# A change to a kernel

A Trainium2 kernel in raw Bass. Each change is traced through the code before it is run; then its result is given, and at the end why.

## The inputs

From the reference program:

~~~python
kernel_name = 'mk_perceiver_d1_seqx_r8_231b06'
~~~

The reference program's inputs, by name, type and shape:

~~~text
x: float32 [64, 64, 128]
ctx_1024: float32 [64, 128, 128]
mask_SxS2_bk1: bool [64, 128]
L0_xattn_Wq: float32 [128, 128]
L0_xattn_Wk: float32 [128, 128]
L0_xattn_Wv: float32 [128, 128]
L0_xattn_wq_h: float32 [128, 8]
L0_xattn_bq_h: float32 [8]
L0_xattn_wk_h: float32 [128, 8]
L0_xattn_bk_h: float32 [8]
L0_xattn_wv_h: float32 [128, 8]
L0_xattn_bv_h: float32 [8]
L0_xattn_Wo: float32 [128, 128]
L0_attn_Wq: float32 [128, 128]
L0_attn_bq: float32 [128]
L0_attn_Wk: float32 [2, 128, 128]
L0_attn_bk: float32 [2, 128]
L0_attn_Wv: float32 [2, 128, 128]
L0_attn_bv: float32 [2, 128]
L0_attn_Wo: float32 [128, 128]
L0_attn_bo: float32 [128]
L0_attn_ln_g: float32 [128]
L0_attn_ln_b: float32 [128]
L0_ffn_ln1_g: float32 [128]
L0_ffn_ln1_b: float32 [128]
L0_ffn_Wqkv: float32 [128, 384]
L0_ffn_Wproj: float32 [128, 128]
L0_ffn_ln2_g: float32 [128]
L0_ffn_ln2_b: float32 [128]
L0_ffn_Wgate: float32 [128, 8]
L0_ffn_W1: float32 [8, 128, 512]
L0_ffn_b1: float32 [8, 512]
L0_ffn_W2: float32 [8, 512, 128]
L0_ffn_b2: float32 [8, 128]
~~~

## The kernel

This version passes the check below. Parts that the changes do not touch are left out, as marked.

~~~python
from contextlib import ExitStack
import concourse.bass as bass
from concourse import mybir
ALU = mybir.AluOpType
ACT = mybir.ActivationFunctionType
F32 = mybir.dt.float32
BF16 = mybir.dt.bfloat16
U32 = mybir.dt.uint32
U8 = mybir.dt.uint8
X = mybir.AxisListType.X
P = 128
D = 128
B, S = 64, 64
KEYS = 128
H, HD = 16, 8
HH = H // 2
HH_DVE = 5
E, CAP = 8, 1024
FF = 512
FC = FF // P
U = 4
GROUPS = B * S // (U * P)
TB = 2
GB = U * TB
EPS = 1e-5
LN_STEPS = 2 * U + 1
SCALE = float(HD) ** -0.5
SLOTS = E * CAP
ZERO_STORES = 4
KV_BANK = (0, 1, 2, 0)
STATE_BANK = ((2, 0), (1, 0))
VW = HD + 1
C_IDENT = 0
C_COS = C_IDENT + P
C_SIN = C_COS + HD // 2
C_NSIN = C_SIN + HD // 2
C_BLOCK = C_NSIN + HD // 2
C_HEAD = C_BLOCK + D
C_RANK = C_HEAD + HH
C_EOFF = C_RANK + E
C_WIDTH = C_EOFF + E
L_IDENT = 0
L_TRI = L_IDENT + P
L_ONES = L_TRI + P
L_CAUSAL = L_ONES + P
L_WIDTH = L_CAUSAL + HH * S
def build_program(nc, t, out):
    xs = nc.dram_tensor("expert_in", [SLOTS, D], F32, kind="Internal").ap()
    ys = nc.dram_tensor("expert_out", [SLOTS, D], F32, kind="Internal").ap()
    x_groups = t["x"].rearrange("(g u w) s d -> g (w s) u d", u=U, w=TB)
    out_groups = out.rearrange("(g u w) s d -> g (w s) u d", u=U, w=TB)
    ctx_groups = t["ctx_1024"].rearrange("(g b) k d -> g k b d", b=GB)
    xs_rows = xs.rearrange("(e p r) d -> e p r d", e=E, p=P)
    ys_rows = ys.rearrange("(e p r) d -> e p r d", e=E, p=P)
    w1_rows = t["w1"]
    w2_rows = t["w2"].rearrange("e (c p) d -> e p c d", p=P)
    with ExitStack() as ctx:
        def sb(name, shape, dt=F32):
            return ctx.enter_context(nc.sbuf_tensor(name, shape, dt))
        names = """const_in weights_in zero_done prep prep_mm prep_cast presets prepared x_in ctx_in
            ln0 z0 z0T_mm ctxT_mm z0T ctxT q0_mm k0_mm v0_mm q0 k0 v0 s0_mm s0_step nmax0 p0 p0T_mm p0T o0_mm o0 y0_mm
            rsum0 x1 ln1 z1 z1T_mm z1T q1_mm q1 kv_mm kv state_mm state_half state o1_mm ln2 n1 n1T_mm n1T y1_mm x1c x2
            ln3 h h_T_mm hT qk_mm qk v_mm vx rope_a rope_b qkr qkT_mm qT kT kx kx_act
            s_mm smax ssub probs pT_mm pT pv_mm rsum attn attnT_mm attnT proj_mm z2 xp ln4 h2n h2g h2 h2T_mm h2T
            logit_mm route shift expd selected pos_mm slots scattered resid saved d_done
            w_in0 w_in1 rows_in0 rows_in1 tok_mm tok hid_mm hid exp_mm expert_out expert_stored
            root0 root1 root2 root3 root4 idx gathered0 gathered1 gather_free partial result result_stored""".split()
        s = {n: ctx.enter_context(nc.semaphore(n)) for n in names}
        cf = sb("const_f32", [P, C_WIDTH])
        cl = sb("const_bf16", [P, L_WIDTH], BF16)
        cl_f32 = sb("const_low_f32", [P, L_WIDTH])
        ident = cf[:, C_IDENT:C_IDENT + P]
# ... lines 73 to 76 left out
        head_mask = cf[:, C_HEAD:C_HEAD + HH]
        rank = cf[:, C_RANK:C_RANK + E]
        eoff = cf[:, C_EOFF:C_EOFF + E]
        ident_l = cl[:, L_IDENT:L_IDENT + P]
        tri_l = cl[:, L_TRI:L_TRI + P]
        ones_l = cl[:, L_ONES:L_ONES + P]
        causal_l = cl[:, L_CAUSAL:L_CAUSAL + HH * S]
# ... lines 84 to 108 left out
        g2 = sb("g2", [P, D])
        b2ln = sb("b2ln", [P, D])
        wgate = sb("wgate", [P, E])
        b1c = sb("b1c", [P, E * FC])
        b2 = sb("b2", [P, E, D])
        zeros = sb("zeros", [P, 2048])
        x_sb = sb("x_sb", [P, U, D])
        ctx_sb = sb("ctx_sb", [P, GB, D])
        ln_parts = sb("ln_parts", [P, 5, U, 6])
# ... lines 118 to 123 left out
        ctxT = sb("ctxT", [P, GB * KEYS])
# ... lines 125 to 128 left out
        smax0 = sb("smax0", [P, U])
        nmax0 = sb("nmax0", [P, U])
# ... lines 131 to 139 left out
        half_state = sb("half_state", [P, 2, TB, 2, D])
        state = sb("state", [P, 2, TB, 2, D])
        z2 = sb("z2", [P, U, D])
        h = sb("h", [P, U, D])
        hT = sb("hT", [P, U * P])
        qk = sb("qk", [P, U, 2 * D])
        rope_a = sb("rope_a", [P, U, 2 * D])
        rope_b = sb("rope_b", [P, U, 2 * D])
        qkr = sb("qkr", [P, U, 2 * D])
        vx = sb("vx", [P, GB, H // 2, 2, VW])
        qblk = sb("qblk", [P, U, 2, P])
# ... lines 151 to 153 left out
        probs = sb("probs", [P, 2, H * S])
        pT = sb("pT", [P, 2, H // 2, P])
        rsum = sb("rsum", [P, U, H])
        attn = sb("attn", [P, U, D])
        attnT = sb("attnT", [P, U * P])
        xp = sb("xp", [P, U, D])
        h2 = sb("h2", [P, U, D])
        h2T = sb("h2T", [P, U * P])
        lg = sb("lg", [P, 2, U, E])
        first = sb("first", [P, 2, U])
# ... lines 164 to 175 left out
        slot = sb("slot", [P, 6, 2, U])
        scatter_idx = sb("scatter_idx", [P, 2, U], U32)
        resid = sb("resid", [P, GROUPS, U, D])
        slots_all = sb("slots_all", [P, GROUPS, 2, U], U32)
        moments_all = sb("moments_all", [P, GROUPS, 2, U])
        gates_all = sb("gates_all", [P, GROUPS, 2, U])
        w1_sb = [sb(f"w1_sb{n}", [P, FF]) for n in range(2)]
        w2_sb = [sb(f"w2_sb{n}", [P, FC, D]) for n in range(2)]
        rows = [b[:, :, :].rearrange("p u (r d) -> p (u r) d", r=2) for b in (rope_a, rope_b)]
        tokT = sb("tokT", [P, 2, 512])
        hid = kx[:, :, :, :, :].rearrange("p (c v) h j k -> p c (v h) (j k)", c=2)
        y_sb = [kv[:, 2 * n:2 * n + 2, :].rearrange("p u (r d) -> p (u r) d", r=4) for n in range(2)]
        gather_idx = [sb(f"gather_idx{n}", [P, 2, U], U32) for n in range(2)]
        gathered = [b[:, :, :].rearrange("p (k v) (r d) -> p k (v r) d", k=2, r=2) for b in (qk, qkr)]
        bank = [ctx.enter_context(nc.psum_tensor(f"bank{n}", [P, 512], F32)) for n in range(8)]
        block = ctx.enter_context(nc.Block())
        def wait_apart(eng, sem, count):
            count = eng.compute_val(count)
            eng.wait_ge(s["weights_in"], 16 * len(LOADS))
            eng.wait_ge(sem, count)
        def wait_past(eng, sem, count):
            if not (isinstance(count, int) and count <= 0):
                eng.wait_ge(sem, count)
        def of_group(kept, g):
            return kept[:, bass.ds(g, 1), :, :].rearrange("p g a b -> p (g a) b")
        def pipeline(eng, iteration):
            iteration(0, None, None)
            iteration(1, 0, None)
            with eng.Fori(0, GROUPS - 2) as g:
                iteration(g + 2, g + 1, g)
            iteration(None, GROUPS - 1, GROUPS - 2)
            iteration(None, None, GROUPS - 1)
        def run(step, g, *more):
            if g is not None:
                step(g, *more)
        def over_tiles(ap, width):
            return ap.unsqueeze(1).broadcast_to([P, U, width])
        def per_tile(b):
            return b[:, :].rearrange("p (u n) -> p u n", u=U)
        LOADS = [(cf[:, :], t["const_f32"]), (cl_f32[:, :], t["const_low"]),
# ... lines 216 to 225 left out
        def _(sp):
            for dst, src in LOADS:
                sp.dma_start(dst, src).then_inc(s["weights_in"], 16)
            sp.dma_start(ctx_sb[:, :, :], ctx_groups[0]).then_inc(s["ctx_in"], 16)
            sp.dma_start(x_sb[:, :, :], x_groups[0]).then_inc(s["x_in"], 16)
            with sp.Fori(0, GROUPS - 1) as g:
                sp.wait_ge(s["ctxT_mm"], (g + 1) * 2)
                sp.dma_start(ctx_sb[:, :, :], ctx_groups[bass.ds(g + 1, 1)].rearrange("a k b d -> (a k) b d"))\
                    .then_inc(s["ctx_in"], 16)
                sp.wait_ge(s["x1"], (g + 1) * U)
                sp.dma_start(x_sb[:, :, :], x_groups[bass.ds(g + 1, 1)].rearrange("a k b d -> (a k) b d"))\
                    .then_inc(s["x_in"], 16)
            def load_expert(e, n, wait_rows=False):
                w_in, rows_in = (s["w_in0"], s["w_in1"])[n], (s["rows_in0"], s["rows_in1"])[n]
                sp.dma_start(w1_sb[n][:, :], w1_rows[bass.ds(e, 1)].rearrange("a p f -> (a p) f"))\
                    .then_inc(w_in, 16)
                sp.dma_start(w2_sb[n][:, :, :], w2_rows[bass.ds(e, 1)].rearrange("a p c d -> (a p) c d"))\
                    .then_inc(w_in, 16)
                sp.dma_start(rows[n], xs_rows[bass.ds(e, 1)].rearrange("a p r d -> (a p) r d"))\
                    .then_inc(rows_in, 16)
            def store_expert(e, n):
                sp.wait_ge(s["expert_out"], (e + 1) * 2)
                sp.dma_start(ys_rows[bass.ds(e, 1)].rearrange("a p r d -> (a p) r d"), y_sb[n])\
                    .then_inc(s["expert_stored"], 16)
                sp.wait_ge(s["expert_stored"], (e + 1) * 16)
            sp.wait_ge(s["scattered"], (GROUPS * U * 2 + ZERO_STORES) * 16)
            for n in range(2):
                load_expert(n, n)
            with sp.Fori(0, E // 2 - 1) as i:
                for n in range(2):
                    store_expert(i * 2 + n, n)
                    load_expert(i * 2 + (n + 2), n)
            for n in range(2):
                store_expert(E - 2 + n, n)
            with sp.Fori(0, GROUPS) as g:
                sp.wait_ge(s["result"], (g + 1) * U)
                sp.dma_start(out_groups[bass.ds(g, 1)].rearrange("a p u d -> (a p) u d"),
                             resid[:, bass.ds(g, 1), :, :].rearrange("p a u d -> p (a u) d"))\
                    .then_inc(s["result_stored"], 16)
            sp.wait_ge(s["result_stored"], GROUPS * 16)
        @block.gpsimd
        def _(pool):
            pool.memset(zeros[:, :], 0.0).then_inc(s["zero_done"], 1)
            pool.wait_ge(s["zero_done"], 1)
            for n in range(ZERO_STORES):
                pool.dma_start(xs.rearrange("(n p r) d -> n p (r d)", n=ZERO_STORES, p=P)[n], zeros[:, :])\
                    .then_inc(s["scattered"], 16)
            pool.memset(qblk[:, :, :, :], 0.0).then_inc(s["presets"], 1)
            pool.memset(vx[:, :, :, :, :], 0.0).then_inc(s["presets"], 1)
            pool.memset(count[:, :, :], 0.0).then_inc(s["presets"], 1)
            pool.memset(xp[:, :, :], 0.0).then_inc(s["resid"], 1)
            pool.memset(minus_half[:, :, :], -0.5).then_inc(s["presets"], 1)
            pool.wait_ge(s["presets"], 4)
            pool.memset(vx[0:S, :, :, 0, HD:VW], 1.0).then_inc(s["presets"], 1)
            pool.memset(vx[S:P, :, :, 1, HD:VW], 1.0).then_inc(s["presets"], 1)
            pool.wait_ge(s["weights_in"], 16 * len(LOADS))
            pool.wait_ge(s["prepared"], 1)
            pool.wait_ge(s["scattered"], ZERO_STORES * 16)
            def root(g, ln, steps, first, many, done):
                pool.wait_ge(ln, (g + 1) * steps)
                pool.tensor_tensor(rstd[:, first:first + many, :], var_eps[:, first:first + many, :],
                                   minus_half[:, 0:many, :], ALU.pow).then_inc(done, 1)
# ... lines 288 to 291 left out
            def b_rope(g):
                pool.wait_ge(s["qk"], (g + 1) * 2)
                halves = qk[:, :, :].rearrange("p u (c k f) -> p (u c) k f", k=2, f=4)
                crossed = rope_b[:, :, :].rearrange("p u (c k f) -> p (u c) k f", k=2, f=4)
                for k, table in ((0, nsin), (1, sin)):
                    pool.tensor_tensor(crossed[:, :, k, :], halves[:, :, 1 - k, :],
                                       table.unsqueeze(1).broadcast_to([P, U * 2 * H, 4]), ALU.mult)\
                        .then_inc(s["rope_b"], 1)
            def c_norm(g):
                pool.wait_ge(s["h2n"], (g + 1) * U)
                pool.tensor_tensor(h2[:, :, :], h2[:, :, :], over_tiles(g2[:, :], D), ALU.mult)\
                    .then_inc(s["h2g"], 1)
                pool.wait_ge(s["h2g"], g + 1)
                pool.tensor_tensor(h2[:, :, :], h2[:, :, :], over_tiles(b2ln[:, :], D), ALU.add)\
                    .then_inc(s["h2"], 1)
            def c_residual(g):
                pool.wait_ge(s["xp"], g + 1)
                pool.tensor_tensor(of_group(resid, g), of_group(resid, g), xp[:, :, :], ALU.add)\
                    .then_inc(s["resid"], 1)
            def c_scatter(g, k):
                if k == 0:
                    wait_apart(pool, s["slots"], g + 1)
                    pool.wait_ge(s["h2"], g + 1)
                for u in range(U):
                    pool.indirect_dma_start(
                        xs, bass.IndirectOffsetOnAxis(scatter_idx[:, k, u:u + 1], 0), h2[:, u, :], None,
                        bounds_check=SLOTS - 1, oob_is_err=False).then_inc(s["scattered"], 16)
            def iteration(a, b, c):
                run(root, a, s["ln0"], LN_STEPS, 0, 1, s["root0"])
                run(root, b, s["ln3"], LN_STEPS + 1, 3, 2, s["root3"])
                run(root, c, s["ln4"], LN_STEPS, 5, 1, s["root4"])
                run(b_rope, b)
                run(c_norm, c)
                run(c_residual, c)
                run(c_scatter, c, 0)
                run(root, a, s["ln1"], LN_STEPS, 1, 1, s["root1"])
                run(a_offset, a)
                run(c_scatter, c, 1)
                run(root, a, s["ln2"], LN_STEPS, 2, 1, s["root2"])
            pipeline(pool, iteration)
            pool.wait_ge(s["expert_stored"], E * 16)
            with pool.Fori(0, GROUPS // 2) as i:
                for n in range(2):
                    pool.wait_ge(s["gather_free"], i * 2 + (n + 1))
                    pool.tensor_copy(gather_idx[n][:, :, :],
                                     slots_all[:, bass.ds(i * 2 + n, 1), :, :].rearrange("p a k u -> p (a k) u"))\
                        .then_inc(s["idx"], 1)
                    wait_apart(pool, s["idx"], i * 2 + (n + 1))
                    for k in range(2):
                        for u in range(U):
                            pool.indirect_dma_start(
                                gathered[n][:, k, u, :], None, ys,
                                bass.IndirectOffsetOnAxis(gather_idx[n][:, k, u:u + 1], 0))\
                                .then_inc((s["gathered0"], s["gathered1"])[n], 16)
        @block.scalar
        def _(act):
            act.wait_ge(s["weights_in"], 16 * len(LOADS))
            act.wait_ge(s["prepared"], 1)
            act.wait_ge(s["presets"], 6)
            def a_context(g, n):
                act.wait_ge(s["ctxT_mm"], g * 2 + n + 1)
                act.activation(ctxT[:, n * 512:(n + 1) * 512], bank[n][:, :], ACT.Copy).then_inc(s["ctxT"], 1)
            def a_z0T(g):
                act.wait_ge(s["z0T_mm"], g + 1)
                act.activation(zT[:, :], bank[2][:, :], ACT.Copy).then_inc(s["z0T"], 1)
            def a_keys(g, n):
                act.wait_ge(s["k0_mm"], g * 2 + n + 1)
# ... lines 359 to 403 left out
            def b_exp(g, u):
                act.wait_ge(s["ssub"], g * U + u + 1)
                act.activation(probs[:, u % 2, :], probs[:, u % 2, :], ACT.Exp, scale=SCALE)\
                    .then_inc(s["probs"], 1)
            def b_probs_T(g, u, n):
                act.wait_ge(s["pT_mm"], (g * U + u) * 2 + n + 1)
                act.activation(pT[:, u % 2, 4 * n:4 * n + 4, :],
                               bank[5][:, :].rearrange("p (j t) -> p j t", j=4), ACT.Copy).then_inc(s["pT"], 1)
            def c_attnT(g):
                act.wait_ge(s["attnT_mm"], g + 1)
                act.activation(attnT[:, :], bank[7][:, :], ACT.Copy).then_inc(s["attnT"], 1)
            def c_h2T(g):
                act.wait_ge(s["h2T_mm"], g + 1)
                act.activation(h2T[:, :], bank[7][:, :], ACT.Copy).then_inc(s["h2T"], 1)
            def c_gates(g):
                act.wait_ge(s["expd"], g * 2 + 1)
                act.activation(expd[:, :, :], shifted[:, :, :], ACT.Exp).then_inc(s["expd"], 1)
            def iteration(a, b, c):
                run(a_context, a, 0)
                run(a_context, a, 1)
                run(c_attnT, c)
                run(a_z0T, a)
                run(b_hT, b)
                run(a_keys, a, 0)
                run(a_keys, a, 1)
                run(a_queries, a)
                run(c_h2T, c)
                run(b_qkT, b)
                run(b_keys, b, 0)
                run(b_keys, b, 1)
                run(a_softmax, a)
                run(a_p0T, a)
                run(c_gates, c)
                run(a_values, a)
                run(b_exp, b, 0)
                run(a_z1T, a)
                run(b_exp, b, 1)
                run(b_probs_T, b, 0, 0)
                run(b_probs_T, b, 0, 1)
                run(b_exp, b, 2)
                run(b_probs_T, b, 1, 0)
                run(a_q1, a)
                run(b_probs_T, b, 1, 1)
                run(b_exp, b, 3)
                run(b_probs_T, b, 2, 0)
                run(b_probs_T, b, 2, 1)
                run(b_probs_T, b, 3, 0)
                run(b_probs_T, b, 3, 1)
                run(a_n1T, a)
            pipeline(act, iteration)
            with act.Fori(0, E) as e:
                for c in range(2):
                    for f in range(FC):
                        wait_apart(act, s["hid_mm"], e * (2 * FC) + c * FC + f + 1)
                        act.activation(hid[:, c, f, :], bank[2 + f][:, :], ACT.Gelu,
                                       bias=b1c[:, bass.ds(e * FC + f, 1)]).then_inc(s["hid"], 1)
        @block.vector
        def _(dve):
            dve.wait_ge(s["weights_in"], 16 * len(LOADS))
            dve.tensor_reduce(wo_sum[:, :], wo_heads[:, :, :].rearrange("p h d -> p d h"), X, ALU.add)\
                .then_inc(s["prep"], 1)
            dve.tensor_copy(cl[:, :], cl_f32[:, :]).then_inc(s["prep_cast"], 1)
            dve.tensor_copy(fill[:, :], mask_u8[:, :]).then_inc(s["prep_cast"], 1)
            dve.wait_ge(s["prep_cast"], 2)
            dve.tensor_scalar(keep[:, :], fill[:, :], -1.0, 1.0, ALU.mult, ALU.add).then_inc(s["prep_cast"], 1)
            dve.wait_ge(s["prep_cast"], 3)
            dve.tensor_scalar(fill[:, :], fill[:, :], -1e9 / SCALE, None, ALU.mult).then_inc(s["prep"], 1)
            dve.tensor_tensor(wq1[:, :], wq1[:, :], ident, ALU.add).then_inc(s["prep"], 1)
            for k in range(4):
                dve.tensor_tensor(wkv[:, k * D:(k + 1) * D], wkv[:, k * D:(k + 1) * D], ident, ALU.add)\
                    .then_inc(s["prep_cast"], 1)
            dve.tensor_scalar(wo1_g[:, :], wo1[:, :], cols[:, 0:1], None, ALU.mult).then_inc(s["prep"], 1)
            dve.tensor_scalar(wqkv_g[:, :], wqkv[:, :], cols[:, 2:3], None, ALU.mult).then_inc(s["prep"], 1)
            for n in range(2):
                dve.tensor_scalar(bcols[:, n, :], ident, 0.0, cols[:, 2 * n + 1:2 * n + 2], ALU.mult, ALU.add)\
                    .then_inc(s["prep_cast"], 1)
            dve.wait_ge(s["prep_mm"], 1)
            dve.tensor_copy(xw[:, :, :], bank[0][:, 0:3 * HD].rearrange("p (c d) -> p c d", c=3))\
                .then_inc(s["prep"], 1)
            dve.tensor_copy(bqk[:, :], bank[1][:, 0:2 * D]).then_inc(s["prep"], 1)
            dve.tensor_copy(bv[0:S, :], bank[1][0:S, 2 * D:2 * D + D // 2]).then_inc(s["prep_cast"], 1)
            dve.tensor_copy(bv[S:P, :], bank[1][S:P, 2 * D + D // 2:3 * D]).then_inc(s["prep"], 1)
            dve.wait_ge(s["prep_cast"], 10)
            dve.tensor_tensor(c1[:, :], bank[2][:, 0:D], bo1[:, :], ALU.add).then_inc(s["prep"], 1)
            dve.wait_ge(s["prep"], 9)
            dve.memset(smax0[:, :], 0.0).then_inc(s["d_done"], 1)
            dve.memset(rsum0[:, :], 0.0).then_inc(s["prepared"], 1)
            dve.memset(nmax0[:, :], 0.0).then_inc(s["gather_free"], 2)
            dve.wait_ge(s["presets"], 6)
            def stats(g, n, sem, src, steps=LN_STEPS):
                at = 5 if n == 4 else n
                for u in range(U):
                    dve.bn_stats(ln_parts[:, n, u, :], src(u)).then_inc(sem, 1)
                wait_apart(dve, sem, g * steps + U)
                for u in range(U):
                    dve.bn_aggr(mv[:, n, u, :], ln_parts[:, n, u, :]).then_inc(sem, 1)
                dve.wait_ge(sem, g * steps + 2 * U)
                dve.tensor_scalar(var_eps[:, at, :], mv[:, n, :, 1], EPS, None, ALU.add).then_inc(sem, 1)
            def normalise(dst, n, k, src, sem):
                for u in range(U):
                    dve.tensor_scalar(dst[:, u, :], src(u), mv[:, n, u, 0:1], rstd[:, k, u:u + 1],
                                      ALU.subtract, ALU.mult).then_inc(sem, 1)
            def x2_tile(g, u):
                return resid[:, bass.ds(g, 1), u, :].rearrange("p a d -> p (a d)")
# ... lines 508 to 527 left out
                dve.tensor_scalar(nmax0[:, :], smax0[:, :], -SCALE, None, ALU.mult).then_inc(s["nmax0"], 1)
# ... lines 529 to 601 left out
                dve.tensor_tensor(qkr[:, :, :], rope_a[:, :, :], rope_b[:, :, :], ALU.add).then_inc(s["qkr"], 1)
# ... lines 603 to 644 left out
            def c_xp(g):
                dve.wait_ge(s["proj_mm"], g + 1)
                dve.wait_ge(s["resid"], g + 1)
                dve.wait_ge(s["z2"], (g + 1) * U)
                dve.tensor_tensor(xp[:, :, :], per_tile(bank[7]), z2[:, :, :], ALU.add).then_inc(s["xp"], 1)
                dve.wait_ge(s["xp"], g + 1)
                stats(g, 4, s["ln4"], lambda u: xp[:, u, :])
            def c_norm(g):
                dve.wait_ge(s["root4"], g + 1)
                dve.wait_ge(s["scattered"], g * (U * 2 * 16) + ZERO_STORES * 16)
                normalise(h2, 4, 5, lambda u: xp[:, u, :], s["h2n"])
            route_steps = 25
            step = [0]
            def link(g, ins):
                step[0] += 1
                ins.then_inc(s["route"], 1)
                dve.wait_ge(s["route"], g * route_steps + step[0])
            def over_experts(ap):
                return ap.unsqueeze(2).broadcast_to([P, U, E])
            def c_select(g):
# ... lines 665 to 682 left out
            def c_slots(g):
# ... lines 684 to 697 left out
                                          ALU.mult, ALU.add))
                link(g, dve.tensor_tensor(slot[:, 4, :, :], slot[:, 2, :, :], slot[:, 3, :, :], ALU.add))
                dve.tensor_copy(scatter_idx[:, :, :], slot[:, 4, :, :]).then_inc(s["slots"], 1)
                dve.tensor_copy(of_group(slots_all, g), slot[:, 2, :, :])
                dve.wait_ge(s["expd"], (g + 1) * 2)
                link(g, dve.tensor_reduce(esum[:, :], expd[:, :, 0:E], X, ALU.add))
                link(g, dve.reciprocal(gate[:, 0, :], esum[:, :]))
# ... lines 705 to 708 left out
            def iteration(a, b, c):
                run(b_stats, b)
                run(a_stats0, a)
                run(c_z2, c)
                run(b_norm, b)
                run(a_norm0, a)
                run(c_xp, c)
                run(b_qk, b, 0)
                run(b_qk, b, 1)
                run(b_rope, b)
                run(c_norm, c)
                run(b_values, b)
                run(b_rope_sum, b)
                run(a_v0, a)
                run(a_softmax, a)
                run(b_keys, b, 0)
                run(b_keys, b, 1)
                run(c_select, c)
                run(a_rsum0, a)
                run(c_slots, c)
                run(b_shift, b, 0)
                run(a_x1, a)
                run(a_norm1, a)
                run(b_shift, b, 1)
                run(a_kv, a, 0)
                run(b_shift, b, 2)
                run(a_kv, a, 1)
                run(b_attention, b, 0)
                run(a_kv, a, 2)
                run(a_kv, a, 3)
                run(b_attention, b, 1)
                run(b_shift, b, 3)
                run(a_state, a, 0)
                run(a_state, a, 1)
                run(b_attention, b, 2)
                run(a_stats2, a)
                run(b_attention, b, 3)
                run(a_norm2, a)
                run(a_x2, a)
            pipeline(dve, iteration)
            with dve.Fori(0, E // 2) as i:
                for n in range(2):
                    for c in range(2):
                        dve.wait_ge(s["tok_mm"], i * 4 + (2 * n + c + 1))
                        dve.tensor_copy(tokT[:, c, :], bank[c][:, :]).then_inc(s["tok"], 1)
                    for c in range(2):
                        dve.wait_ge(s["exp_mm"], i * 4 + (2 * n + c + 1))
                        dve.tensor_tensor(y_sb[n][:, 4 * c:4 * c + 4, :], per_tile(bank[6 + c]),
                                          b2[:, bass.ds(i * 2 + n, 1), :].broadcast_to([P, 4, D]), ALU.add)\
                            .then_inc(s["expert_out"], 1)
            with dve.Fori(0, GROUPS // 2) as i:
                for n in range(2):
                    dve.wait_ge((s["gathered0"], s["gathered1"])[n], (i + 1) * (U * 2 * 16))
                    for k in range(2):
                        for u in range(U):
                            acc = resid[:, bass.ds(i * 2 + n, 1), u, :].rearrange("p a d -> p (a d)")
                            if k == 1:
                                dve.wait_ge(s["partial"], i * (2 * U) + (n * U + u + 1))
                            ins = dve.scalar_tensor_tensor(
                                out=acc, in0=gathered[n][:, k, u, :],
                                scalar=gates_all[:, bass.ds(i * 2 + n, 1), k, u:u + 1].rearrange("p a u -> p (a u)"),
                                in1=acc, op0=ALU.mult, op1=ALU.add)
                            ins.then_inc(s["partial"] if k == 0 else s["result"], 1)
                    dve.wait_ge(s["result"], i * (2 * U) + (n + 1) * U)
                    dve.memset(smax0[:, :], 0.0).then_inc(s["gather_free"], 1)
        @block.tensor
        def _(pe):
            pe.wait_ge(s["weights_in"], 16 * len(LOADS))
            for k in range(3):
                pe.matmul(bank[0][:, k * HD:(k + 1) * HD], xw_T[:, k, :], xw_h[:, k, :], start=True, stop=True)
            pe.wait_ge(s["prep_cast"], 9)
            pe.matmul(bank[1][:, 0:3 * D], bcols[:, 1, :], wqkv[:, :], start=True, stop=True)
            pe.matmul(bank[2][:, 0:D], bcols[:, 0, :], wo1[:, :], start=True, stop=True).then_inc(s["prep_mm"], 1)
            pe.wait_ge(s["prepared"], 1)
            pe.wait_ge(s["presets"], 6)
            def transposes(dst, src, sem, ready, counts):
                for u in range(U):
# ... lines 786 to 794 left out
            def a_z0T(g):
                transposes(bank[2], z, s["z0T_mm"], s["z0"], g * U)
# ... lines 797 to 817 left out
            def a_p0T(g):
                transposes(bank[2], p0, s["p0T_mm"], s["p0"], g * U)
# ... lines 820 to 832 left out
            def a_z1T(g):
                transposes(bank[2], z, s["z1T_mm"], s["z1"], g * U)
# ... lines 835 to 868 left out
            def a_n1T(g):
                transposes(bank[1], z, s["n1T_mm"], s["n1"], g * U)
# ... lines 871 to 942 left out
            def c_h2T(g):
                pe.wait_ge(s["h2"], g + 1)
                for u in range(U):
                    mm = pe.transpose(bank[7][:, u * P:(u + 1) * P], h2[:, u, :], ident)
                mm.then_inc(s["h2T_mm"], 1)
# ... lines 948 to 964 left out
            def iteration(a, b, c):
                run(a_context, a, 0)
                run(a_context, a, 1)
                run(c_attnT, c)
                run(c_project, c)
                run(a_z0T, a)
                run(a_keys, a, 0)
                run(a_keys, a, 1)
                run(b_hT, b)
                run(b_qk, b, 0)
                run(b_qk, b, 1)
                run(b_values, b)
                run(a_queries, a)
                run(a_v0, a)
                run(c_h2T, c)
                run(c_logits, c)
                run(a_scores, a)
                run(b_qkT, b)
                run(a_p0T, a)
                run(a_values, a)
                run(c_count, c)
                run(b_scores, b, 0)
                run(a_y0, a)
                run(a_z1T, a)
                run(b_scores, b, 1)
                run(b_probs_T, b, 0, 0)
                run(a_kv, a, 0)
                run(b_probs_T, b, 0, 1)
                run(a_kv, a, 1)
                run(b_scores, b, 2)
                run(b_attend, b, 0)
                run(a_kv, a, 2)
                run(b_probs_T, b, 1, 0)
                run(a_kv, a, 3)
                run(b_probs_T, b, 1, 1)
                run(a_q1, a)
                run(b_scores, b, 3)
                run(b_attend, b, 1)
                run(a_states, a, 0)
                run(b_probs_T, b, 2, 0)
                run(b_probs_T, b, 2, 1)
                run(a_states, a, 1)
                run(b_attend, b, 2)
                run(b_probs_T, b, 3, 0)
                run(a_read_states, a)
                run(b_probs_T, b, 3, 1)
                run(b_attend, b, 3)
                run(a_n1T, a)
                run(a_y1, a)
            pipeline(pe, iteration)
            with pe.Fori(0, E // 2) as i:
                for n in range(2):
                    pe.wait_ge((s["w_in0"], s["w_in1"])[n], (i + 1) * 32)
                    pe.wait_ge((s["rows_in0"], s["rows_in1"])[n], (i + 1) * 16)
                    for c in range(2):
                        for r in range(4):
                            mm = pe.transpose(bank[c][:, r * P:(r + 1) * P], rows[n][:, 4 * c + r, :], ident)
                        mm.then_inc(s["tok_mm"], 1)
                    for c in range(2):
                        pe.wait_ge(s["tok"], i * 4 + (2 * n + c + 1))
# ... lines 1025 to 1036 left out
def constants():
# ... lines 1038 to 1047 left out
    f[:, C_HEAD:C_HEAD + HH] = (p[:, None] // HD) % HH == np.arange(HH)[None, :]
    f[:, C_RANK:C_RANK + E] = E - np.arange(E)
    f[:, C_EOFF:C_EOFF + E] = np.arange(E) * CAP - 1
    b = np.zeros((P, L_WIDTH), np.float32)
    b[:, L_IDENT:L_IDENT + P] = np.eye(P)
    b[:, L_TRI:L_TRI + P] = p[:, None] <= p[None, :]
    b[:, L_ONES:L_ONES + P] = 1.0
# ... lines 1055 to 1057 left out
def kernel(**inputs):
# ... lines 1059 to 1097 left out
    t = {
        n: nc.dram_tensor("in_" + n, list(v.shape), mybir.dt.from_np(v.dtype), kind="ExternalInput").ap()
        for n, v in arrays.items()}
    out = nc.dram_tensor("out", [B, S, D], F32, kind="ExternalOutput").ap()
# ... lines 1102 to 1105 left out
~~~

## The check

Each version is built for the chip and then run in the instruction-level simulator with its race detector on. The run must end, and the outputs must be finite and agree with the reference within bounds. A version can fail by a data race, a semaphore race, a deadlock, NaN or inf, wrong values, a read of memory that it has not written, or a refusal by the build. The simulator fills memory that was never written with NaN and refuses most reads of bytes that still belong to an earlier tile.

## Change 1, to the kernel above

~~~diff
--- before.py
+++ after.py
@@ -26,7 +26,10 @@
 LN_STEPS = 2 * U + 1
 SCALE = float(HD) ** -0.5
 SLOTS = E * CAP
+TOKENS = B * S
 ZERO_STORES = 4
+ROW = D + 1
+EMPTY = 65536.0
 KV_BANK = (0, 1, 2, 0)
 STATE_BANK = ((2, 0), (1, 0))
 VW = HD + 1
@@ -38,33 +41,36 @@
 C_HEAD = C_BLOCK + D
 C_RANK = C_HEAD + HH
 C_EOFF = C_RANK + E
-C_WIDTH = C_EOFF + E
+C_ROWID = C_EOFF + E
+C_WIDTH = C_ROWID + 2 * U
 L_IDENT = 0
 L_TRI = L_IDENT + P
 L_ONES = L_TRI + P
 L_CAUSAL = L_ONES + P
 L_WIDTH = L_CAUSAL + HH * S
 def build_program(nc, t, out):
-    xs = nc.dram_tensor("expert_in", [SLOTS, D], F32, kind="Internal").ap()
-    ys = nc.dram_tensor("expert_out", [SLOTS, D], F32, kind="Internal").ap()
+    xs = nc.dram_tensor("expert_in", [SLOTS, ROW], F32, kind="Internal").ap()
+    contributions = nc.dram_tensor("contributions", [2 * TOKENS, D], F32, kind="Internal").ap()
+    contributions_of = contributions.rearrange("(k g p u) d -> g p k u d", k=2, g=GROUPS, p=P)
     x_groups = t["x"].rearrange("(g u w) s d -> g (w s) u d", u=U, w=TB)
     out_groups = out.rearrange("(g u w) s d -> g (w s) u d", u=U, w=TB)
     ctx_groups = t["ctx_1024"].rearrange("(g b) k d -> g k b d", b=GB)
     xs_rows = xs.rearrange("(e p r) d -> e p r d", e=E, p=P)
-    ys_rows = ys.rearrange("(e p r) d -> e p r d", e=E, p=P)
     w1_rows = t["w1"]
     w2_rows = t["w2"].rearrange("e (c p) d -> e p c d", p=P)
     with ExitStack() as ctx:
         def sb(name, shape, dt=F32):
             return ctx.enter_context(nc.sbuf_tensor(name, shape, dt))
-        names = """const_in weights_in zero_done prep prep_mm prep_cast presets prepared x_in ctx_in
+        names = """const_in weights_in prep prep_mm prep_cast presets prepared x_in ctx_in
             ln0 z0 z0T_mm ctxT_mm z0T ctxT q0_mm k0_mm v0_mm q0 k0 v0 s0_mm s0_step nmax0 p0 p0T_mm p0T o0_mm o0 y0_mm
             rsum0 x1 ln1 z1 z1T_mm z1T q1_mm q1 kv_mm kv state_mm state_half state o1_mm ln2 n1 n1T_mm n1T y1_mm x1c x2
             ln3 h h_T_mm hT qk_mm qk v_mm vx rope_a rope_b qkr qkT_mm qT kT kx kx_act
             s_mm smax ssub probs pT_mm pT pv_mm rsum attn attnT_mm attnT proj_mm z2 xp ln4 h2n h2g h2 h2T_mm h2T
             logit_mm route shift expd selected pos_mm slots scattered resid saved d_done
             w_in0 w_in1 rows_in0 rows_in1 tok_mm tok hid_mm hid exp_mm expert_out expert_stored
-            root0 root1 root2 root3 root4 idx gathered0 gathered1 gather_free partial result result_stored""".split()
+            root0 root1 root2 root3 root4 blank_done row_id h2_twin y_idx
+            contributed0 contributed1 partial result result_stored""".split()
+        names += [f"joined{g}" for g in range(GROUPS)]
         s = {n: ctx.enter_context(nc.semaphore(n)) for n in names}
         cf = sb("const_f32", [P, C_WIDTH])
         cl = sb("const_bf16", [P, L_WIDTH], BF16)
@@ -77,6 +83,7 @@
         head_mask = cf[:, C_HEAD:C_HEAD + HH]
         rank = cf[:, C_RANK:C_RANK + E]
         eoff = cf[:, C_EOFF:C_EOFF + E]
+        row_id0 = cf[:, C_ROWID:C_ROWID + 2 * U].rearrange("p (k u) -> p k u", k=2)
         ident_l = cl[:, L_IDENT:L_IDENT + P]
         tri_l = cl[:, L_TRI:L_TRI + P]
         ones_l = cl[:, L_ONES:L_ONES + P]
@@ -111,7 +118,7 @@
         wgate = sb("wgate", [P, E])
         b1c = sb("b1c", [P, E * FC])
         b2 = sb("b2", [P, E, D])
-        zeros = sb("zeros", [P, 2048])
+        blank = sb("blank", [P, 8, ROW])
         x_sb = sb("x_sb", [P, U, D])
         ctx_sb = sb("ctx_sb", [P, GB, D])
         ln_parts = sb("ln_parts", [P, 5, U, 6])
@@ -143,8 +150,9 @@
         h = sb("h", [P, U, D])
         hT = sb("hT", [P, U * P])
         qk = sb("qk", [P, U, 2 * D])
-        rope_a = sb("rope_a", [P, U, 2 * D])
-        rope_b = sb("rope_b", [P, U, 2 * D])
+        rope_space = [sb(f"rope_space{n}", [P, 8, ROW]) for n in range(2)]
+        rope_a, rope_b = [b[:, :, :].rearrange("p r d -> p (r d)")[:, 0:U * 2 * D]
+                          .rearrange("p (u c) -> p u c", u=U) for b in rope_space]
         qkr = sb("qkr", [P, U, 2 * D])
         vx = sb("vx", [P, GB, H // 2, 2, VW])
         qblk = sb("qblk", [P, U, 2, P])
@@ -157,7 +165,9 @@
         attn = sb("attn", [P, U, D])
         attnT = sb("attnT", [P, U * P])
         xp = sb("xp", [P, U, D])
-        h2 = sb("h2", [P, U, D])
+        h2_rows = sb("h2_rows", [P, 2, U, ROW])
+        h2 = h2_rows[:, 0, :, 0:D]
+        row_id = h2_rows[:, :, :, D]
         h2T = sb("h2T", [P, U * P])
         lg = sb("lg", [P, 2, U, E])
         first = sb("first", [P, 2, U])
@@ -176,17 +186,20 @@
         slot = sb("slot", [P, 6, 2, U])
         scatter_idx = sb("scatter_idx", [P, 2, U], U32)
         resid = sb("resid", [P, GROUPS, U, D])
-        slots_all = sb("slots_all", [P, GROUPS, 2, U], U32)
         moments_all = sb("moments_all", [P, GROUPS, 2, U])
         gates_all = sb("gates_all", [P, GROUPS, 2, U])
         w1_sb = [sb(f"w1_sb{n}", [P, FF]) for n in range(2)]
         w2_sb = [sb(f"w2_sb{n}", [P, FC, D]) for n in range(2)]
-        rows = [b[:, :, :].rearrange("p u (r d) -> p (u r) d", r=2) for b in (rope_a, rope_b)]
+        rows = rope_space
         tokT = sb("tokT", [P, 2, 512])
         hid = kx[:, :, :, :, :].rearrange("p (c v) h j k -> p c (v h) (j k)", c=2)
         y_sb = [kv[:, 2 * n:2 * n + 2, :].rearrange("p u (r d) -> p (u r) d", r=4) for n in range(2)]
-        gather_idx = [sb(f"gather_idx{n}", [P, 2, U], U32) for n in range(2)]
-        gathered = [b[:, :, :].rearrange("p (k v) (r d) -> p k (v r) d", k=2, r=2) for b in (qk, qkr)]
+        y_idx = [sb(f"y_idx{n}", [P, 8], U32) for n in range(2)]
+        joined = [b[:, :, :].rearrange("p (k v) (r d) -> p k (v r) d", k=2, r=2) for b in (qk, qkr)]
+        joined += [b[:, :, :].rearrange("p (k u) d -> p k u d", k=2) for b in (ctx_sb,)]
+        joined += [ctxT[:, :].rearrange("p (k u d) -> p k u d", k=2, u=U)]
+        joined += [b[:, :, :, :, :].rearrange("p k b u d -> p k (b u) d") for b in (half_state, state)]
+        joined += [probs[:, n, :].rearrange("p (k u d) -> p k u d", k=2, u=U) for n in range(2)]
         bank = [ctx.enter_context(nc.psum_tensor(f"bank{n}", [P, 512], F32)) for n in range(8)]
         block = ctx.enter_context(nc.Block())
         def wait_apart(eng, sem, count):
@@ -235,41 +248,36 @@
                 sp.wait_ge(s["x1"], (g + 1) * U)
                 sp.dma_start(x_sb[:, :, :], x_groups[bass.ds(g + 1, 1)].rearrange("a k b d -> (a k) b d"))\
                     .then_inc(s["x_in"], 16)
-            def load_expert(e, n, wait_rows=False):
-                w_in, rows_in = (s["w_in0"], s["w_in1"])[n], (s["rows_in0"], s["rows_in1"])[n]
+            def load_rows(e, n):
+                sp.dma_start(rows[n][:, :, :], xs_rows[bass.ds(e, 1)].rearrange("a p r d -> (a p) r d"))\
+                    .then_inc((s["rows_in0"], s["rows_in1"])[n], 16)
+            def load_weights(e, n):
+                w_in = (s["w_in0"], s["w_in1"])[n]
                 sp.dma_start(w1_sb[n][:, :], w1_rows[bass.ds(e, 1)].rearrange("a p f -> (a p) f"))\
                     .then_inc(w_in, 16)
                 sp.dma_start(w2_sb[n][:, :, :], w2_rows[bass.ds(e, 1)].rearrange("a p c d -> (a p) c d"))\
                     .then_inc(w_in, 16)
-                sp.dma_start(rows[n], xs_rows[bass.ds(e, 1)].rearrange("a p r d -> (a p) r d"))\
-                    .then_inc(rows_in, 16)
-            def store_expert(e, n):
-                sp.wait_ge(s["expert_out"], (e + 1) * 2)
-                sp.dma_start(ys_rows[bass.ds(e, 1)].rearrange("a p r d -> (a p) r d"), y_sb[n])\
-                    .then_inc(s["expert_stored"], 16)
-                sp.wait_ge(s["expert_stored"], (e + 1) * 16)
+            for n in range(2):
+                load_weights(n, n)
             sp.wait_ge(s["scattered"], (GROUPS * U * 2 + ZERO_STORES) * 16)
             for n in range(2):
-                load_expert(n, n)
+                load_rows(n, n)
             with sp.Fori(0, E // 2 - 1) as i:
                 for n in range(2):
-                    store_expert(i * 2 + n, n)
-                    load_expert(i * 2 + (n + 2), n)
+                    sp.wait_ge(s["tok_mm"], i * 4 + (2 * n + 2))
+                    sp.wait_ge(s["y_idx"], i * 2 + (n + 1))
+                    load_rows(i * 2 + (n + 2), n)
+                    sp.wait_ge(s["exp_mm"], i * 4 + (2 * n + 2))
+                    load_weights(i * 2 + (n + 2), n)
             for n in range(2):
-                store_expert(E - 2 + n, n)
-            with sp.Fori(0, GROUPS) as g:
-                sp.wait_ge(s["result"], (g + 1) * U)
-                sp.dma_start(out_groups[bass.ds(g, 1)].rearrange("a p u d -> (a p) u d"),
-                             resid[:, bass.ds(g, 1), :, :].rearrange("p a u d -> p (a u) d"))\
-                    .then_inc(s["result_stored"], 16)
-            sp.wait_ge(s["result_stored"], GROUPS * 16)
+                sp.wait_ge(s[f"contributed{n}"], (GROUPS + SLOTS // P // 2) * 16)
+            for g in range(GROUPS):
+                sp.dma_start(joined[g], contributions_of[g]).then_inc(s[f"joined{g}"], 16)
         @block.gpsimd
         def _(pool):
-            pool.memset(zeros[:, :], 0.0).then_inc(s["zero_done"], 1)
-            pool.wait_ge(s["zero_done"], 1)
-            for n in range(ZERO_STORES):
-                pool.dma_start(xs.rearrange("(n p r) d -> n p (r d)", n=ZERO_STORES, p=P)[n], zeros[:, :])\
-                    .then_inc(s["scattered"], 16)
+            pool.memset(blank[:, :, :], 0.0).then_inc(s["blank_done"], 1)
+            pool.wait_ge(s["blank_done"], 1)
+            pool.memset(blank[:, :, D:ROW], EMPTY).then_inc(s["blank_done"], 1)
             pool.memset(qblk[:, :, :, :], 0.0).then_inc(s["presets"], 1)
             pool.memset(vx[:, :, :, :, :], 0.0).then_inc(s["presets"], 1)
             pool.memset(count[:, :, :], 0.0).then_inc(s["presets"], 1)
@@ -279,6 +287,11 @@
             pool.memset(vx[0:S, :, :, 0, HD:VW], 1.0).then_inc(s["presets"], 1)
             pool.memset(vx[S:P, :, :, 1, HD:VW], 1.0).then_inc(s["presets"], 1)
             pool.wait_ge(s["weights_in"], 16 * len(LOADS))
+            pool.wait_ge(s["blank_done"], 2)
+            for n in range(ZERO_STORES):
+                pool.dma_start(xs.rearrange("(n p a r) d -> n p a r d", n=ZERO_STORES, p=P, r=8)[n],
+                               blank[:, :, :].unsqueeze(1).broadcast_to([P, SLOTS // (ZERO_STORES * P * 8), 8, ROW]))\
+                    .then_inc(s["scattered"], 16)
             pool.wait_ge(s["prepared"], 1)
             pool.wait_ge(s["scattered"], ZERO_STORES * 16)
             def root(g, ln, steps, first, many, done):
@@ -299,11 +312,13 @@
                         .then_inc(s["rope_b"], 1)
             def c_norm(g):
                 pool.wait_ge(s["h2n"], (g + 1) * U)
-                pool.tensor_tensor(h2[:, :, :], h2[:, :, :], over_tiles(g2[:, :], D), ALU.mult)\
-                    .then_inc(s["h2g"], 1)
+                pool.tensor_tensor(h2, h2, over_tiles(g2[:, :], D), ALU.mult).then_inc(s["h2g"], 1)
                 pool.wait_ge(s["h2g"], g + 1)
-                pool.tensor_tensor(h2[:, :, :], h2[:, :, :], over_tiles(b2ln[:, :], D), ALU.add)\
-                    .then_inc(s["h2"], 1)
+                pool.tensor_tensor(h2, h2, over_tiles(b2ln[:, :], D), ALU.add).then_inc(s["h2"], 1)
+            def c_blank(g):
+                for k in range(2):
+                    pool.dma_start(contributions_of[bass.ds(g, 1)].rearrange("a p k u d -> (a p) k u d")[:, k],
+                                   blank[:, 0:U, 0:D]).then_inc(s[f"contributed{k}"], 16)
             def c_residual(g):
                 pool.wait_ge(s["xp"], g + 1)
                 pool.tensor_tensor(of_group(resid, g), of_group(resid, g), xp[:, :, :], ALU.add)\
@@ -312,9 +327,12 @@
                 if k == 0:
                     wait_apart(pool, s["slots"], g + 1)
                     pool.wait_ge(s["h2"], g + 1)
+                    pool.wait_ge(s["row_id"], g + 2)
+                else:
+                    wait_apart(pool, s["h2_twin"], g + 1)
                 for u in range(U):
                     pool.indirect_dma_start(
-                        xs, bass.IndirectOffsetOnAxis(scatter_idx[:, k, u:u + 1], 0), h2[:, u, :], None,
+                        xs, bass.IndirectOffsetOnAxis(scatter_idx[:, k, u:u + 1], 0), h2_rows[:, k, u, :], None,
                         bounds_check=SLOTS - 1, oob_is_err=False).then_inc(s["scattered"], 16)
             def iteration(a, b, c):
                 run(root, a, s["ln0"], LN_STEPS, 0, 1, s["root0"])
@@ -322,6 +340,7 @@
                 run(root, c, s["ln4"], LN_STEPS, 5, 1, s["root4"])
                 run(b_rope, b)
                 run(c_norm, c)
+                run(c_blank, c)
                 run(c_residual, c)
                 run(c_scatter, c, 0)
                 run(root, a, s["ln1"], LN_STEPS, 1, 1, s["root1"])
@@ -329,20 +348,18 @@
                 run(c_scatter, c, 1)
                 run(root, a, s["ln2"], LN_STEPS, 2, 1, s["root2"])
             pipeline(pool, iteration)
-            pool.wait_ge(s["expert_stored"], E * 16)
-            with pool.Fori(0, GROUPS // 2) as i:
+            for n in range(2):
+                pool.wait_ge(s[f"contributed{n}"], GROUPS * 16)
+            with pool.Fori(0, E // 2) as i:
                 for n in range(2):
-                    pool.wait_ge(s["gather_free"], i * 2 + (n + 1))
-                    pool.tensor_copy(gather_idx[n][:, :, :],
-                                     slots_all[:, bass.ds(i * 2 + n, 1), :, :].rearrange("p a k u -> p (a k) u"))\
-                        .then_inc(s["idx"], 1)
-                    wait_apart(pool, s["idx"], i * 2 + (n + 1))
-                    for k in range(2):
-                        for u in range(U):
+                    wait_apart(pool, s["y_idx"], i * 2 + (n + 1))
+                    for c in range(2):
+                        wait_apart(pool, s["expert_out"], i * 4 + (2 * n + c + 1))
+                        for r in range(4 * c, 4 * c + 4):
                             pool.indirect_dma_start(
-                                gathered[n][:, k, u, :], None, ys,
-                                bass.IndirectOffsetOnAxis(gather_idx[n][:, k, u:u + 1], 0))\
-                                .then_inc((s["gathered0"], s["gathered1"])[n], 16)
+                                contributions, bass.IndirectOffsetOnAxis(y_idx[n][:, r:r + 1], 0), y_sb[n][:, r, :],
+                                None, bounds_check=2 * TOKENS - 1, oob_is_err=False)\
+                                .then_inc(s[f"contributed{n}"], 16)
         @block.scalar
         def _(act):
             act.wait_ge(s["weights_in"], 16 * len(LOADS))
@@ -415,6 +432,9 @@
             def c_h2T(g):
                 act.wait_ge(s["h2T_mm"], g + 1)
                 act.activation(h2T[:, :], bank[7][:, :], ACT.Copy).then_inc(s["h2T"], 1)
+            def c_twin(g):
+                act.wait_ge(s["h2"], g + 1)
+                act.activation(h2_rows[:, 1, :, 0:D], h2, ACT.Copy).then_inc(s["h2_twin"], 1)
             def c_gates(g):
                 act.wait_ge(s["expd"], g * 2 + 1)
                 act.activation(expd[:, :, :], shifted[:, :, :], ACT.Exp).then_inc(s["expd"], 1)
@@ -428,6 +448,7 @@
                 run(a_keys, a, 1)
                 run(a_queries, a)
                 run(c_h2T, c)
+                run(c_twin, c)
                 run(b_qkT, b)
                 run(b_keys, b, 0)
                 run(b_keys, b, 1)
@@ -457,6 +478,12 @@
                         wait_apart(act, s["hid_mm"], e * (2 * FC) + c * FC + f + 1)
                         act.activation(hid[:, c, f, :], bank[2 + f][:, :], ACT.Gelu,
                                        bias=b1c[:, bass.ds(e * FC + f, 1)]).then_inc(s["hid"], 1)
+            with act.Fori(0, GROUPS) as g:
+                act.wait_ge(s["result"], (g + 1) * U)
+                act.dma_start(out_groups[bass.ds(g, 1)].rearrange("a p u d -> (a p) u d"),
+                              resid[:, bass.ds(g, 1), :, :].rearrange("p a u d -> p (a u) d"))\
+                    .then_inc(s["result_stored"], 16)
+            act.wait_ge(s["result_stored"], GROUPS * 16)
         @block.vector
         def _(dve):
             dve.wait_ge(s["weights_in"], 16 * len(LOADS))
@@ -488,7 +515,7 @@
             dve.wait_ge(s["prep"], 9)
             dve.memset(smax0[:, :], 0.0).then_inc(s["d_done"], 1)
             dve.memset(rsum0[:, :], 0.0).then_inc(s["prepared"], 1)
-            dve.memset(nmax0[:, :], 0.0).then_inc(s["gather_free"], 2)
+            dve.tensor_copy(row_id, row_id0).then_inc(s["row_id"], 1)
             dve.wait_ge(s["presets"], 6)
             def stats(g, n, sem, src, steps=LN_STEPS):
                 at = 5 if n == 4 else n
@@ -653,6 +680,8 @@
                 dve.wait_ge(s["root4"], g + 1)
                 dve.wait_ge(s["scattered"], g * (U * 2 * 16) + ZERO_STORES * 16)
                 normalise(h2, 4, 5, lambda u: xp[:, u, :], s["h2n"])
+                dve.wait_ge(s["row_id"], g + 1)
+                dve.tensor_scalar(row_id, row_id, float(P * U), None, ALU.add).then_inc(s["row_id"], 1)
             route_steps = 25
             step = [0]
             def link(g, ins):
@@ -698,7 +727,6 @@
                                           ALU.mult, ALU.add))
                 link(g, dve.tensor_tensor(slot[:, 4, :, :], slot[:, 2, :, :], slot[:, 3, :, :], ALU.add))
                 dve.tensor_copy(scatter_idx[:, :, :], slot[:, 4, :, :]).then_inc(s["slots"], 1)
-                dve.tensor_copy(of_group(slots_all, g), slot[:, 2, :, :])
                 dve.wait_ge(s["expd"], (g + 1) * 2)
                 link(g, dve.tensor_reduce(esum[:, :], expd[:, :, 0:E], X, ALU.add))
                 link(g, dve.reciprocal(gate[:, 0, :], esum[:, :]))
@@ -748,6 +776,9 @@
             pipeline(dve, iteration)
             with dve.Fori(0, E // 2) as i:
                 for n in range(2):
+                    wait_apart(dve, s[f"contributed{n}"], (i + 1) * (8 * 16))
+                    dve.wait_ge((s["rows_in0"], s["rows_in1"])[n], (i + 1) * 16)
+                    dve.tensor_copy(y_idx[n][:, :], rows[n][:, :, D]).then_inc(s["y_idx"], 1)
                     for c in range(2):
                         dve.wait_ge(s["tok_mm"], i * 4 + (2 * n + c + 1))
                         dve.tensor_copy(tokT[:, c, :], bank[c][:, :]).then_inc(s["tok"], 1)
@@ -756,21 +787,16 @@
                         dve.tensor_tensor(y_sb[n][:, 4 * c:4 * c + 4, :], per_tile(bank[6 + c]),
                                           b2[:, bass.ds(i * 2 + n, 1), :].broadcast_to([P, 4, D]), ALU.add)\
                             .then_inc(s["expert_out"], 1)
-            with dve.Fori(0, GROUPS // 2) as i:
-                for n in range(2):
-                    dve.wait_ge((s["gathered0"], s["gathered1"])[n], (i + 1) * (U * 2 * 16))
-                    for k in range(2):
-                        for u in range(U):
-                            acc = resid[:, bass.ds(i * 2 + n, 1), u, :].rearrange("p a d -> p (a d)")
-                            if k == 1:
-                                dve.wait_ge(s["partial"], i * (2 * U) + (n * U + u + 1))
-                            ins = dve.scalar_tensor_tensor(
-                                out=acc, in0=gathered[n][:, k, u, :],
-                                scalar=gates_all[:, bass.ds(i * 2 + n, 1), k, u:u + 1].rearrange("p a u -> p (a u)"),
-                                in1=acc, op0=ALU.mult, op1=ALU.add)
-                            ins.then_inc(s["partial"] if k == 0 else s["result"], 1)
-                    dve.wait_ge(s["result"], i * (2 * U) + (n + 1) * U)
-                    dve.memset(smax0[:, :], 0.0).then_inc(s["gather_free"], 1)
+            for g in range(GROUPS):
+                dve.wait_ge(s[f"joined{g}"], 16)
+                for k in range(2):
+                    for u in range(U):
+                        if k == 1:
+                            dve.wait_ge(s["partial"], g * U + u + 1)
+                        dve.scalar_tensor_tensor(
+                            out=resid[:, g, u, :], in0=joined[g][:, k, u, :], scalar=gates_all[:, g, k, u:u + 1],
+                            in1=resid[:, g, u, :], op0=ALU.mult, op1=ALU.add)\
+                            .then_inc(s["partial"] if k == 0 else s["result"], 1)
         @block.tensor
         def _(pe):
             pe.wait_ge(s["weights_in"], 16 * len(LOADS))
@@ -1018,7 +1044,7 @@
                     pe.wait_ge((s["rows_in0"], s["rows_in1"])[n], (i + 1) * 16)
                     for c in range(2):
                         for r in range(4):
-                            mm = pe.transpose(bank[c][:, r * P:(r + 1) * P], rows[n][:, 4 * c + r, :], ident)
+                            mm = pe.transpose(bank[c][:, r * P:(r + 1) * P], rows[n][:, 4 * c + r, 0:D], ident)
                         mm.then_inc(s["tok_mm"], 1)
                     for c in range(2):
                         pe.wait_ge(s["tok"], i * 4 + (2 * n + c + 1))
@@ -1048,6 +1074,8 @@
     f[:, C_HEAD:C_HEAD + HH] = (p[:, None] // HD) % HH == np.arange(HH)[None, :]
     f[:, C_RANK:C_RANK + E] = E - np.arange(E)
     f[:, C_EOFF:C_EOFF + E] = np.arange(E) * CAP - 1
+    place = np.arange(2)[None, :, None] * TOKENS + p[:, None, None] * U + np.arange(U)[None, None, :] - P * U
+    f[:, C_ROWID:C_ROWID + 2 * U] = place.reshape(P, 2 * U)
     b = np.zeros((P, L_WIDTH), np.float32)
     b[:, L_IDENT:L_IDENT + P] = np.eye(P)
     b[:, L_TRI:L_TRI + P] = p[:, None] <= p[None, :]
~~~

### Trace

1. Hunks in order.
- Constants: TOKENS = 4096, ROW = 129, EMPTY = 65536.0; GROUPS = 4096/512 = 8. C_WIDTH grows by 8.
- DRAM: `xs` becomes [8192, 129]; `ys` is replaced by `contributions` [8192, 128], viewed "(k g p u) d -> g p k u d".
- Semaphores: adds blank_done, row_id, h2_twin, y_idx, contributed0/1, joined0..7.
- SBUF: `blank` [P,8,129]; `rope_space` holds rope_a/b and `rows`; `h2_rows` [P,2,4,129] holds h2, its twin and row_id; `y_idx`; eight `joined` views.
- SP: load_rows and load_weights split, new waits, `joined` loads.
- Pool: blank stores to xs, c_blank, new scatter waits, scatter of y_sb into `contributions`.
- ACT: c_twin, output stores.
- DVE: row_id init and add, wait on contributed{n}, y_idx copy, unrolled combine.
- PE: transposes take columns 0:D. Host: `place` table.

2. Row ids. `place` = k·4096 + p·4 + u − 512. DVE `c_norm(g)` adds 512 each group, so group g holds k·4096 + g·512 + p·4 + u, which is the row index of "(k g p u)". Group 0, k=0, p=0, u=0 gives 0; group 7, k=1, p=127, u=3 gives 8191. All are exact in fp32. The init copy makes row_id 1, the add for g waits g+1 and makes it g+2, and `c_scatter` waits `g + 2`. Does the add overwrite ids that group g−1's scatters still read? `dve.wait_ge(s["scattered"], g * (U * 2 * 16) + ZERO_STORES * 16)` precedes it, and that value is everything issued so far, because group g's scatters need row_id g+2.

3. Twin copy. ACT `c_twin(g)` waits h2 ≥ g+1, reads h2 and writes `h2_rows[:, 1, :, 0:D]`. The k=1 scatter waits h2_twin ≥ g+1. The previous k=1 scatters are complete through scattered → h2n → h2g → h2. The next normalise into h2 waits for scattered, which includes the k=1 scatters that followed h2_twin. A cycle? Pool produces h2 in `c_norm`, early in its iteration, and ACT already waited on it through `c_h2T`; the Pool wait on h2_twin comes later in the same iteration. Cross dependencies in a_offset and the b_ steps are left out.

4. Blank stores to xs. "(n p a r) d" with n=4, p=128, r=8 gives a=2, matching the broadcast [P,2,8,129]. The Trainium skill, "DMA: Bandwidth & Descriptors", allows a repeated source. `blank_done` ≥ 2 precedes the stores, and Pool waits scattered ≥ 64 before any scatter. Empty slots carry id 65536, beyond `bounds_check=2 * TOKENS - 1`, with `oob_is_err=False`.

5. Counting contributed{n}. `c_blank(g)` issues one DMA per k, each +16 on contributed{k}: after 8 groups, 128 each. In the expert loop each (i, n) issues 8 scatters: +128 on contributed{n}. Four trips give 128 + 512 = 640. SP waits (8 + 8192//128//2)·16 = (8+32)·16 = 640, the full total. Pool waits 128 on both before the first scatter, so blanks land before scattered rows.

6. DVE wait `wait_apart(dve, s[f"contributed{n}"], (i + 1) * (8 * 16))`. Question: can a partial set of DMAs meet it? i=0: 128, the eight blanks; no scatter has been issued, since scatters wait for y_idx, which follows this wait. i=1: 256, blanks plus the 8 scatters of trip 0 for buffer n; trip 1's scatters need y_idx ≥ 3+n, produced after the wait. i=3: 512 likewise. Each value is the total of all DMAs issuable at that point, so only full completion meets it. That also protects y_idx[n] and y_sb[n] from overwrite while the previous scatter reads them.

7. Pool expert waits. y_idx ≥ 2i+n+1 and expert_out ≥ 4i+2n+c+1: i=0,n=0: 1, then 1, 2; i=3,n=1: 8, then 15, 16. DVE increments y_idx once and expert_out twice per (i,n), with rows 4c..4c+3 written per c, the rows Pool scatters. The counts agree. Each real id occurs in one slot, so destinations are unique.

8. SP reloads. `load_rows(2i+n+2, n)` waits tok_mm ≥ 4i+2n+2 (both transpose sets of expert 2i+n) and y_idx ≥ 2i+n+1, the two readers of rows[n]. `load_weights` waits exp_mm ≥ 4i+2n+2, the last matmuls of that expert; the lines using w1/w2 are left out, and DVE's exp_mm waits use the same numbering. Semaphore w_in{n}: PE waits (i+1)·32; the next pair is issued only after exp_mm, which follows that wait. rows_in{n}: PE and DVE both wait (i+1)·16, and the next load follows tok_mm and y_idx. The early `load_weights(n, n)` write dedicated tensors. The first load_rows waits for scattered = (64+4)·16, as group 7's c stage follows its b stage that used rope_a/b. Deadlock check for i=0,n=0: expert 0 needs only preloaded data; SP then serves expert 2, then waits tok_mm ≥ 4 of expert 1, also preloaded. The chain advances.

9. Removed blocks. `store_expert` carried expert_out and expert_stored waits, replaced in steps 6 to 8. The `nmax0` memset went with gather_free; nmax0 is written by `tensor_scalar(nmax0, smax0, ...)`, and its reader is left out. The reduce after the removed slots_all copy keeps its expd wait.

10. New DVE row_id copy. Its neighbours are the rsum0 memset and a presets wait; it reads cf, after weights_in. Strided [P,2,4] fp32 operands are element-aligned. The copy fp32 → U32 into y_idx has the form of `tensor_copy(scatter_idx, slot[:, 4])`. The normalise into h2 and the row_id add touch disjoint columns.

11. `joined` views. qk, qkr, ctx_sb, ctxT: 1024 floats each; half_state, state: 2·2·2·128 = 1024; probs[:, n]: 16·64 = 1024. Eight entries, shape [P,2,4,128]. None aliases kx (hid), kv (y_sb), tokT or rope_space. Earlier users finished in the pipeline, which precedes the scatters that SP's 640 covers. Every contributions row was blanked, so no unwritten DRAM is read. Each joined{g} has one DMA and a wait of 16. partial and result counts are g·4+u+1 and (g+1)·4; ACT's store waits (g+1)·4 and ends on result_stored = 128.

12. Dropped tokens. Before, the gather used `slot[:, 2]`; now an unscattered token reads zero. Equality needs a zero gate or no overflow; c_slots is partly left out. Space: blank shrinks by 4064 bytes, h2_rows grows by 2080; no growth. Semaphores rise by nine.

13. Weighing. No step reached a failure. The riskiest new access is DVE's rewrite of y_idx[n] and y_sb[n] while the earlier scatters read them; the `contributed{n}` wait at (i+1)·128 closes it. Remaining risks are the builder's handling of 129-wide DMAs, out-of-bounds scatters, and ordering through unseen lines. The version is expected to pass.

Verdict before the run: it passes the check (chance of passing: 70 in 100).

### Result

The version failed with a data race.

~~~text
RaceCondition: Single-core race (core 0)
READ(resid) without proper synchronization with prior op WRITE(resid) which is Pool instruction #178, but this READ is only synchronized with Pool instructions through #175.
Prior Instruction I-356 :  PL TensorTensor wait:S[xp]>=8 out=[dt.float32@resid_set+3584:[[4096, 128], [1, 512]]] in=[dt.float32@resid_set+3584:[[4096, 128], [1, 512]], dt.float32@xp_set:[[512, 128], [1, 512]]] op=AluOpType.add  update:S[resid]++1
Current Instruction I-2233 : DVE TensorScalarPtr wait:S[joined7]>=16 out=[dt.float32@resid_set+3584:[[4096, 128], [1, 128]]] in=[dt.float32@probs_set+1024:[[2048, 128], [1, 128]], dt.float32@gates_all_set+56:[[64, 128], [1, 1]], dt.float32@resid_set+3584:[[4096, 128], [1, 128]]] op0=AluOpType.mult reverse0=False op1=AluOpType.add reverse1=False apply_transpose=False is_tensor_scalar_addr=False is_scalar_tensor_tensor=True is_tensor_tensor_scan=False negate_second_output=False  update:S[partial]++1
~~~

## Trying a fix

In the message, Pool #178 is `c_residual(7)`: it waits `xp` >= 8, writes `resid` at +3584 and raises `resid`. The DVE combine for group 7 reads those bytes with only `joined7` >= 16, and is synchronized with Pool through #175. Before the change, `gathered` followed Pool's wait on `idx`, raised by a `tensor_copy` after every `c_residual`. The change removed that copy. Its `contributed` and `joined` counts follow DMAs that Pool issues after `c_residual(7)` without waiting for its completion. Earlier groups are covered by `c_xp(g)`, which waits `resid` >= g+1; no printed wait asks for the last increment. The `xp` memset adds one and eight groups add eight, so the combine needs `resid` >= `GROUPS + 1`. DVE is the reader; ACT's stores inherit the order through `result`.

~~~diff
--- before.py
+++ after.py
@@ -788,4 +788,5 @@
                                           b2[:, bass.ds(i * 2 + n, 1), :].broadcast_to([P, 4, D]), ALU.add)\
                             .then_inc(s["expert_out"], 1)
+            dve.wait_ge(s["resid"], GROUPS + 1)
             for g in range(GROUPS):
                 dve.wait_ge(s[f"joined{g}"], 16)
~~~

The wait for 9 is met only when the memset and all eight residual additions have completed, so every read and write of `resid` in the combine follows Pool #178. Pool needs nothing from the combine to get there, so no cycle arises, and no space is added. The count rests on no left-out line raising `resid`. What stays open is the last stores and the values, above all for dropped tokens, which the race kept from being compared. Chance of passing: 87 in 100.

The patched version passed the check.

The pass confirms that one wait for the full count of `resid` closes the race, that the count of 9 is reached without a deadlock, and that the stores and values left open by the forecast meet the check; the patched version was not run on a chip. It cures the fault and keeps the whole change. It gives up only a start of the combine before the last residual add.

## Why change 1 failed

The rule comes from the message: a chain of waits orders Pool's compute instructions only up to the latest compute instruction whose completion someone in the chain waited for, by a wait or an explicit drain. Issuing a later DMA is no such wait. The Trainium skill, "GPSIMD Engine Reference", agrees: completion gates whoever waits on the semaphore and does not hold back the next Pool instruction.

On a chip the whole expert phase lies between them, so harm there is unsettled (not run).

The trace in hindsight. Step 9 went wrong. It listed the waits of `store_expert` and the `nmax0` memset, but skipped the removed Pool gather loop with its `tensor_copy` and `wait_apart(pool, s["idx"], ...)`.

Step 11 counted `partial` and `result` and traced the `joined` buffers behind `in0`, but never asked who last wrote `in1=resid[:, g, u, :]`. Its phrase "Earlier users finished in the pipeline" speaks of the buffers behind `joined`, not of `resid`. The patched version leaves those buffers as they were.

The gap could be read from the printed code: in `iteration(None, None, GROUPS - 1)` only `c_scatter` DMAs follow `c_residual` on Pool, and `c_xp` has already run its last wait on `resid`. Step 13's "No step reached a failure" followed from these omissions.

To carry over. When a change removes a wait, by any engine, for the completion of a compute instruction, list the earlier writes of the engine that ran the instruction and compare each semaphore's final count with its highest wait. A write may have lost its order with a later reader where no wait that leads to the reader counts the completion of that write or of a later compute instruction on the same engine; here it was the write of the last pipeline trip, which only DMA issues followed.
